# A change to a kernel

A Trainium2 kernel in raw Bass. Each change is traced through the code before it is run; then its result is given, and at the end why.

## The inputs

From the reference program:

~~~python
kernel_name = 'mk_xattn_ffn_d2_seqx_r8_87b434'
~~~

The reference program's inputs, by name, type and shape:

~~~text
x: float32 [32, 64, 512]
ctx_4096: float32 [32, 64, 512]
L0_xattn_Wq: float32 [512, 4096]
L0_xattn_bq: float32 [4096]
L0_xattn_Wkv: float32 [512, 2048]
L0_xattn_bkv: float32 [2048]
L0_xattn_Wo: float32 [4096, 512]
L0_xattn_bo: float32 [512]
L0_ffn_gate_w: float32 [512, 8]
L0_ffn_up_w: float32 [512, 1024]
L0_ffn_down_w: float32 [1024, 512]
L0_ffn_fc1_w: float32 [512, 256]
L0_ffn_fc2_w: float32 [256, 512]
L0_ffn_expert_w: float32 [256, 256]
L0_ffn_ln_gamma: float32 [512]
L0_ffn_ln_beta: float32 [512]
L1_xattn_wq: float32 [512, 512]
L1_xattn_wk: float32 [128, 512]
L1_xattn_wv: float32 [128, 512]
L1_xattn_wo: float32 [512, 512]
L1_xattn_ln_w: float32 [512]
L1_ffn_W_gate: float32 [512, 8]
L1_ffn_b_gate: float32 [8]
L1_ffn_W_e: float32 [8, 512, 512]
L1_ffn_b_e: float32 [8, 512]
~~~

## The kernel

This version passes the check below. Parts that the changes do not touch are left out, as marked.

~~~python
from contextlib import ExitStack
import concourse.bass as bass
from concourse import mybir
F32 = mybir.dt.float32
F16 = mybir.dt.float16
U32 = mybir.dt.uint32
ACT = mybir.ActivationFunctionType
ALU = mybir.AluOpType
AX = mybir.AxisListType
ds = bass.ds
P = 128
D = 512
KC = D // P
NTOK = 32 * 64
NT = NTOK // P
NC = 4
CH = NTOK // NC
TC = CH // P
BC = CH // 64
NG = 8
# ... lines 21 to 36 left out
def w(eng, sem, value):
    if not (isinstance(value, int) and value <= 0):
        eng.wait_ge(sem, value)
def build(nc, x, ctxT, wB, biasB, bo, up, down, small0, fc2, gam, bet, wq1, wkv1, wo1, lnw, we, be, bg, out):
    with ExitStack() as stack:
# ... lines 42 to 50 left out
        R2 = sb("R2", 21504)
# ... lines 52 to 55 left out
        yn = sb("yn", D, F32)
# ... lines 57 to 79 left out
        GW = 10240
# ... lines 81 to 119 left out
        x_in = [sem(f"x_in{c}") for c in range(NC)]
        const_in, gb_in, be_in, out_done = sem("const_in"), sem("gb_in"), sem("be_in"), sem("out_done")
        w_scaled, w_hi, w_lo = sem("w_scaled"), sem("w_hi"), sem("w_lo")
# ... lines 123 to 125 left out
        n_bn, n_mv, n_arg, n_ln, n_r0, n_a, n_a2, n_b, n_r = (sem("n_" + s) for s in "bn mv arg ln r0 a a2 b r".split())
        n_xn, n_hi, n_lo, n_turned, n_stored = (sem("n_" + s) for s in "xn hi lo turned stored".split())
# ... lines 128 to 133 left out
        u_mm, u_rel, u_sq, u_hi, u_lo = (sem("u_" + s) for s in "mm rel sq hi lo".split())
        g_mm, g_top, g_sum = sem("g_mm"), sem("g_top"), sem("g_sum")
        f_mm, f_rt, f_y, f_t, f_g, f_b, f_add = (sem("f_" + s) for s in "mm rt y t g b add".split())
# ... lines 137 to 141 left out
        b_t, b_tev, b_o, b_on, b_ohi, b_olo = (sem("b_" + s) for s in "t tev o on ohi olo".split())
        a_to, a_toev, a_y, a_add = (sem("a_" + s) for s in "to toev y add".split())
        r_mm, r_lg, r_top, r_idx, r_f, r_m1, r_m2, r_mask = (sem("r_" + s) for s in "mm lg top idx f m1 m2 mask".split())
# ... lines 145 to 154 left out
        def _(sp):
# ... lines 156 to 188 left out
            sp.wait_ge(bo_added, NT)
# ... lines 190 to 202 left out
            sp.wait_ge(w_lo, 48)
# ... lines 204 to 207 left out
            sp.wait_ge(out_done, 16 * NT)
        @block.gpsimd
        def _(pool):
# ... lines 211 to 217 left out
            def split(conv, src, hi, lo, scale=WS, row_scale=None):
# ... lines 219 to 226 left out
                g.tensor_scalar(hi, src, 1.0, 1.0, ALU.mult, ALU.mult).then_inc(w_hi, 1)
                pool.wait_ge(w_hi, conv + 1)
                g.tensor_tensor(lo, src, hi, ALU.subtract).then_inc(w_lo, 1)
# ... lines 230 to 236 left out
            def group_piece(k, slot, arrivals, par, j):
                alone(pool, raw_in[slot], arrivals * 16)
                off, n = ((0, 2048), (4096, 1024), (6144, 2048))[j]
                hi, lo = halves(R2, GW * par + off, n)
                split(k, raw[:, slot, 0:n], hi, lo)
            def add_bo(c):
                for t in range(c * TC, (c + 1) * TC):
                    pool.wait_ge(n_xn, t + 1)
                    g.tensor_tensor(X[:, t, :], X[:, t, :], bob, ALU.add).then_inc(bo_added, 1)
# ... lines 246 to 249 left out
            for h in range(2):
# ... lines 251 to 255 left out
                last.then_inc(w0_half if h == 0 else w_lo, 1)
# ... lines 257 to 264 left out
            pool.wait_ge(w_lo, 2)
# ... lines 266 to 282 left out
            with pool.Fori(0, 3) as i:
                for par in range(2):
                    pool.wait_ge(y_mm, i * 32 + 16 * (par + 1))
                    for j in range(3):
                        k = 3 * par + j
                        group_piece(i * 6 + 10 + k, k % 2, i * 3 + 5 + k // 2 + 1, par, j)
# ... lines 289 to 310 left out
            pool.wait_ge(n_lo, NT + TC)
            split(39, raw[:, 0, :], *halves(AW, 6144, 2048))
            for m, e in enumerate(EXPERT_ORDER):
                if m == 2:
                    pool.wait_ge(u_mm, 12 * NC)
                if m == 4:
                    pool.wait_ge(g_mm, NC)
                    g.memset(ks[:, :, :, 3, :], 0.0).then_inc(z_ready, 1)
                    g.memset(qs[:, :, 3, :], 0.0).then_inc(z_ready, 1)
                    pool.wait_ge(f_mm, 2 * NT)
                    pool.wait_ge(n_lo, 2 * NT + 1)
                    pool.wait_ge(z_ready, 3)
                    pool.wait_ge(w_lo, 44)
# ... lines 324 to 327 left out
            def add_experts(n):
                for e in range(1, NE):
# ... lines 330 to 332 left out
                    g.tensor_tensor(acc, acc, tmp[:, e % 2, :], ALU.add).then_inc(e_acc, 1)
                pool.wait_ge(e_acc, n * (NE - 1) + NE - 1)
                xt = X[:, ds(n, 1), :].rearrange("p a d -> p (a d)")
                g.tensor_tensor(xt, xt, acc, ALU.add).then_inc(x_done, 1)
            add_experts(0)
            with pool.Fori(1, NT) as n:
                add_experts(n)
        def newton(dve, s, k, n, sem_r0, sem_a, sem_a2, sem_b, sem_r):
# ... lines 341 to 346 left out
            nc.vector.tensor_scalar(a_, b_, -0.5, 1.5, ALU.mult, ALU.add).then_inc(sem_b, 1)
# ... lines 348 to 355 left out
        cbn = cstat[:, 0:24].rearrange("p (t k) -> p t k", t=TC)
        cmv = cstat[:, 24:32].rearrange("p (t k) -> p t k", t=TC)
        croot = cstat[:, 32:56]
        def chunk_stats(dve, c, tile):
            for t in range(TC):
                nc.vector.bn_stats(cbn[:, t, :], tile(t)).then_inc(n_bn, 1)
            chunk_var(dve, c)
        def chunk_var(dve, c):
            for t in range(TC):
                alone(dve, n_bn, c * TC + (t + 1))
                nc.vector.bn_aggr(cmv[:, t, :], cbn[:, t, :]).then_inc(n_mv, 1)
            dve.wait_ge(n_mv, c * TC + TC)
            nc.vector.tensor_scalar(croot[:, 0:TC], cmv[:, :, 1], EPS, None, ALU.add).then_inc(n_arg, 1)
# ... lines 369 to 372 left out
        def chunk_xn(dve, n, t, xt, buf):
            if t >= 2:
                dve.wait_ge(n_lo, n - 1)
            nc.vector.tensor_scalar(buf[:, t % 2, :], xt, cmv[:, t, 0:1], croot[:, 5 * TC + t:5 * TC + t + 1],
                                    ALU.subtract, ALU.mult).then_inc(n_xn, 1)
        def tile_lo(dve, n, par, src, turned=None):
            dve.wait_ge(n_hi, n + 1)
            w(dve, n_turned, n - 1 if turned is None else turned)
            nc.vector.tensor_tensor(xs[:, par, 1, :], src, xs[:, par, 0, :], ALU.subtract).then_inc(n_lo, 1)
        def tile_hi(act, n, par, src, turned=None):
            act.wait_ge(n_xn, n + 1)
            w(act, n_turned, n - 1 if turned is None else turned)
            nc.scalar.activation(xs[:, par, 0, :], src, ACT.Copy).then_inc(n_hi, 1)
        def tile_turn(pe, n, par, bank, stored):
            pe.wait_ge(n_lo, n + 1)
            w(pe, n_stored, stored)
            for sk in range(2 * KC):
                last = pe.transpose(banks16[bank][:, sk * P:(sk + 1) * P],
                                    xs[:, par, sk // KC, (sk % KC) * P:(sk % KC + 1) * P], ident)
            last.then_inc(n_turned, 1)
# ... lines 393 to 396 left out
        def norm_stats(dve, n, par, xt, rms=False):
            s = stat[:, 16 * par:16 * par + 16]
            nc.vector.bn_stats(s[:, 0:6], xt).then_inc(n_bn, 1)
            alone(dve, n_bn, n + 1)
            nc.vector.bn_aggr(s[:, 6:8], s[:, 0:6]).then_inc(n_mv, 1)
            dve.wait_ge(n_mv, n + 1)
            nc.vector.tensor_scalar(s[:, 8:9], s[:, 7:8], 1.0 + EPS if rms else 1.0, EPS * EPS if rms else EPS,
                                    ALU.mult, ALU.add).then_inc(n_arg, 1)
        def norm_root(act, n, par):
            root(act, stat[:, 16 * par + 8:16 * par + 14], 1, n - 24, n_arg, n_ln, n_r0)
        def norm_apply(dve, n, par, xt, buf):
            s = stat[:, 16 * par:16 * par + 16]
            newton(dve, s[:, 8:14], 1, n - 24, n_r0, n_a, n_a2, n_b, n_r)
            nc.vector.tensor_scalar(buf, xt, s[:, 6:7], s[:, 13:14], ALU.subtract, ALU.mult).then_inc(n_xn, 1)
        def attn_stat(n):
            return n * 2 + 30 if not isinstance(n, int) or n > 1 else 32 + n
        def ffn_stat(n):
            return n * 2 + 35 if not isinstance(n, int) or n < NT - 2 else 48 + n
        def attn_turn(n):
            return n * 2 + 31 if not isinstance(n, int) or n > 0 else 32
        def ffn_turn(n):
            return n * 2 + 34 if not isinstance(n, int) or n < NT - 1 else 63
        def n_is_first(n):
            return isinstance(n, int) and n == 0
        def has(n, back):
            return not isinstance(n, int) or 0 <= n - back < NT
        def x_tile(n):
            return X[:, n, :] if isinstance(n, int) else X[:, ds(n, 1), :].rearrange("p a d -> p (a d)")
        @block.tensor
        def _(pe):
            pe.wait_ge(id_ready, 1)
            for t in range(TC):
                tile_turn(pe, t, t % 2, 2 + t % 2, t - 1)
            def group3(dst, pairs, incs, last_needs=None):
                m = len(pairs) * len(PASSES)
                k = 0
                for a, b in pairs:
                    if k == m - len(PASSES) and last_needs is not None:
# ... lines 435 to 438 left out
                if incs is not None:
                    last.then_inc(incs, 1)
                return last
            def b_proj(s, c, par, j):
                n = s * 6 + j
                w(pe, p_lo, n - 1)
                if isinstance(s, int) and s < NC and j == 4:
                    pe.wait_ge(w_lo, 3 if s == 0 else s + 4)
                if j < 5:
                    W_ = WBq[par] if j < 4 else WBkv[par]
# ... lines 449 to 452 left out
                else:
                    for t in range(TC):
                        last = group3(banks[1][:, t * P:(t + 1) * P],
                                      [(lambda p, k=k: CT[:, c, p, k, t * P:(t + 1) * P],
                                        lambda p, k=k: WBkv[par][:, p, k, P:2 * P]) for k in range(KC)], None)
# ... lines 458 to 471 left out
            def b_pv(s, jb):
                pe.wait_ge(t_ev, s * 2 + jb // 2 + 1)
                if jb == 0:
                    pe.wait_ge(p_lo, s * 6 + 6)
                if jb >= 2:
                    pe.wait_ge(o_lo, s * 4 + jb - 1)
                out_v = banks[6 + jb % 2].rearrange("p (h b l) -> p h b l", h=HG, b=2)
                for bb in range(2):
                    b = 2 * jb + bb
                    for p in range(2):
                        last = pe.matmul(out_v[:, :, bb, :], V[:, b, p, :],
                                         PTb[:, b * 256:(b + 1) * 256], start=(p == 0), stop=(p == 1))
                last.then_inc(o_mm, 1)
            def b_out(s, par, t):
                pe.wait_ge(o_lo, s * 4 + t + 1)
                if t >= 2:
                    pe.wait_ge(y_add, s * 4 + t - 1)
                group3(banks[4 + t % 2], [(lambda p, h=h: oT[:, p, h, t * P:(t + 1) * P],
                                           lambda p, h=h: WBo[par][:, p, h, :]) for h in range(HG)], y_mm)
# ... lines 491 to 496 left out
            def ffn_job(c, q):
                kind, m = JOBS[q]
                if q >= 2:
                    bank_read(c, q - 2)
                if isinstance(c, int) and c == 0 and kind != UP:
                    pe.wait_ge(w_lo, 31 if kind == FC1 else 33)
                wt, src, n = {UP: (Wup, T1, KC), FC1: (Wfc1, T1, KC), EX: (Wex, xlT, 2)}[kind]
                if q == 5:
                    for t in range(TC):
                        mm = group3(banks[5][:, t * NE:(t + 1) * NE],
                                    [(lambda p, k=k: T1[:, p, k, t * P:(t + 1) * P],
                                      lambda p, k=k: Wg0[:, p, k, :]) for k in range(KC)], None)
                    mm.then_inc(g_mm, 1)
                    pe.wait_ge(u_lo, c * 12 + 4)
                group3(banks[q % 2], [(lambda p, k=k: wt[:, p, k, m * P:(m + 1) * P], lambda p, k=k: src[:, p, k, :])
                                      for k in range(n)], u_mm)
            def b_step(s, c, par, last, norm=None):
                def turn(t):
                    if norm is not None:
                        tile_turn(pe, norm + t, t % 2, 2 + t % 2, norm + t - 1)
                pe.wait_ge(p_lo, s * 6 + 5)
                b_scores(s, 0)
                b_scores(s, 1)
                if last:
                    for t in range(TC):
                        b_out(s - 1, par, t)
# ... lines 523 to 542 stand in the diff
                    if not last:
                        b_proj(*nxt, j)
                if not last and c == NC - 1:
                    pe.wait_ge(w_lo, group_ready(s))
# ... lines 547 to 551 left out
                b_pv(s, 0)
                b_pv(s, 1)
                proj(4)
                b_pv(s, 2)
                b_pv(s, 3)
                proj(5)
                for t in range(TC):
                    if not (isinstance(s, int) and s == NG * NC - 2):
                        b_out(s, par, t)
# ... lines 561 to 563 left out
                if norm is not None:
                    pe.wait_ge(n_stored, norm + TC)
            def group_ready(s):
                if isinstance(s, int):
                    return conv_of_group((s + 1) // NC, 2) + 1
                i, k = s_parts[0], s_parts[1]
                return i * 6 + (7 + 3 * (1 + (k + 1) // NC))
# ... lines 571 to 573 left out
            for j in range(6):
                if j == 2:
                    pe.wait_ge(w_lo, 1)
# ... lines 577 to 579 left out
                if j in (2, 3):
                    for t in (0, 1) if j == 2 else (2, 3):
                        tile_turn(pe, TC + t, t % 2, 2 + t % 2, TC + t - 1)
            pe.wait_ge(n_stored, 2 * TC)
            for s in range(NC):
                b_step(s, s, 0, False, (s + 2) * TC if s < 2 else None)
            with pe.Fori(0, 3) as i:
                for k in range(8):
                    s_parts[0], s_parts[1] = i, k
# ... lines 589 to 596 stand in the diff
                        pe.wait_ge(f_y, c * TC + t - 1)
                    bd, bf = (6, 7) if t % 2 == 0 else (2, 3)
                    tt = slice(t * P, (t + 1) * P)
                    if t == 0 and isinstance(c, int):
                        pe.wait_ge(w_lo, 36)
                    if t == 0:
                        pe.wait_ge(u_lo, c * 12 + 11)
                    group3(banks[bd], [(lambda p, k=k: hT[:, p, k, tt], lambda p, k=k: Wdn[:, p, k, :])
                                       for k in range(INT // P)], f_mm, (u_lo, c * 12 + 12) if t == 0 else None)
                    group3(banks[bf], [(lambda p, k=k: eoT[:, p, k, tt], lambda p, k=k: Wfc2[:, p, k, :])
                                       for k in range(2)], f_mm)
                    n = c * TC + NT + TC
                    if last and t == 0:
                        tile_turn(pe, 32, 0, 4, 32)
                    elif not last and t < 2:
                        for u in (2 * t, 2 * t + 1):
# ... lines 613 to 619 stand in the diff
            def project(n, ctx_t, tt):
                pe.wait_ge(n_stored, attn_turn(n) + 1)
                group3(banks[0], [(lambda p, k=k: tt[:, p, k, :], lambda p, k=k: Wq1[:, p, k, :]) for k in range(KC)], a_q)
                group3(banks[1][:, 0:256], [(lambda p, k=k: ctx_t(p, k), lambda p, k=k: Wkv1[:, p, k, :])
# ... lines 624 to 631 left out
            def turn_k(n):
                pe.wait_ge(a_kdup, n + 1)
                for g in range(NG):
# ... lines 635 to 660 left out
            def weigh_v(n, b):
                pe.wait_ge(b_tev, n * 2 + b + 1)
                if b == 1:
                    pe.wait_ge(b_on, n * 2 + 1)
                for blk in range(16):
                    g = blk % NG
                    for p in range(2):
                        last = pe.matmul(banks[6][:, blk * 16:(blk + 1) * 16], PT1[:, blk * P:(blk + 1) * P],
                                         V1[:, b, p, g * 16:(g + 1) * 16], start=(p == 0), stop=(p == 1))
                last.then_inc(b_o, 1)
# ... lines 671 to 686 left out
            def expert(n, e, tt):
                if isinstance(n, int) and n == 0:
                    pe.wait_ge(w_lo, 41 + EXPERT_ORDER.index(e))
                if not (isinstance(n, int) and n == 0 and e < 2):
# ... lines 691 to 693 left out
            def attn_step(n, buf, ctx_t):
                one, two, more = has(n, 1), has(n, 2), has(n, -1)
                scores(n, 0)
                if two:
                    expert(n - 2, 6, T2[buf])
                scores(n, 1)
                if two:
                    expert(n - 2, 7, T2[buf])
                if one:
                    tile_turn(pe, ffn_stat(n - 1), 0, 7, ffn_turn(n - 1))
                turn_p(n, 0)
# ... lines 705 to 722 stand in the diff
                if more:
                    turn_q(n + 1)
                if one:
                    expert(n - 1, 3, T2[1 - buf])
                if more:
# ... lines 728 to 730 left out
                if one:
                    expert(n - 1, 4, T2[1 - buf])
                    expert(n - 1, 5, T2[1 - buf])
            def ctx_tile(n):
                return lambda p, k: CT[:, n // TC, p, k, (n % TC) * P:(n % TC + 1) * P]
            pe.wait_ge(w_lo, 40)
# ... lines 737 to 742 left out
            pe.wait_ge(w_lo, 48)
# ... lines 744 to 748 left out
            for n in range(NT - 2, NT):
                attn_step(n, n % 2, ctx_tile(n + 1) if n < NT - 1 else None)
            n = NT - 1
            for e in (6, 7):
                expert(n - 1, e, T2[1 - n % 2])
            tile_turn(pe, ffn_stat(n), 0, 7, ffn_turn(n))
# ... lines 755 to 758 left out
        def _(act):
# ... lines 760 to 764 left out
            for t in range(TC):
                tile_hi(act, t, t % 2, xnB[:, t % 2, :])
# ... lines 767 to 771 left out
            def bias_col(g, a):
                return biases[:, ds(g + a, 1)] if not isinstance(g, int) else biases[:, g + a:g + a + 1]
            def proj_hi(s, g, j):
# ... lines 775 to 777 left out
                elif j == 4:
                    sc.activation(kT[:, 0, :], banks[0], ACT.Identity, bias=bias_col(g, 32)).then_inc(p_hi, 1)
                else:
                    v = banks[1].rearrange("p (t d) -> p t d", t=TC)
                    for odd in range(2):
                        for half in range(2):
                            last = sc.activation(V[64 * half:64 * half + 64, odd:BC:2, 0, :],
                                                 v[64 * odd:64 * odd + 64], ACT.Copy, scale=UN)
                    last.then_inc(p_hi, 1)
            def o_part(s, g, jb):
                alone(act, o_mm, s * 4 + jb + 1)
                sc.activation(oT[:, 0, :, jb * P:(jb + 1) * P], banks[6 + jb % 2].rearrange("p (h n) -> p h n", h=HG), ACT.Identity,
                              bias=bias_col(g, 40)).then_inc(o_hi, 1)
            def b_step(s, g, gn, last, norm=None):
# ... lines 792 to 794 left out
                def hi(t):
                    if norm is not None:
                        tile_hi(act, norm + t, t % 2, xnB[:, t % 2, :])
                def turned_x(t):
                    if norm is not None and norm < NT:
                        x_turned(norm + t, t)
                    elif norm is not None:
                        tile_store(act, norm + t, 2 + t % 2, T1[:, :, :, t * P:(t + 1) * P].rearrange("p s k n -> p (s k) n"))
# ... lines 803 to 812 left out
                if last:
                    chunk_root(act, norm // TC)
                    exp(0)
                    exp(1)
                    phi(0)
# ... lines 818 to 830 stand in the diff
                proj(0)
                phi(0)
                phi(1)
                proj(1)
# ... lines 835 to 837 left out
                if norm is not None:
                    chunk_root(act, norm // TC)
                proj(3)
                o_part(s, g, 0)
                o_part(s, g, 1)
                hi(0)
                proj(4)
                hi(1)
                o_part(s, g, 2)
                o_part(s, g, 3)
                proj(5)
                turned_x(0)
                hi(2)
                turned_x(1)
                hi(3)
                turned_x(2)
                turned_x(3)
# ... lines 855 to 857 left out
            tile_hi(act, 4, 0, xnB[:, 0, :])
            tile_hi(act, 5, 1, xnB[:, 1, :])
# ... lines 860 to 862 left out
            tile_hi(act, 6, 0, xnB[:, 0, :])
            x_turned(5, 1)
            tile_hi(act, 7, 1, xnB[:, 1, :])
# ... lines 866 to 870 left out
            for s in range(NC):
                b_step(s, 0, (s + 1) // NC, False, (s + 2) * TC if s < 2 else None)
            with act.Fori(0, 3) as i:
                for k in range(8):
                    b_step(i * 8 + (NC + k), i * 2 + (1 + k // NC), i * 2 + (1 + (k + 1) // NC), False)
            for s in range(28, 32):
                b_step(s, s // NC, (s + 1) // NC, s == 31, NT if s == 31 else None)
            act.wait_ge(y_mm, NG * NC * TC)
            def y_root(n):
                root(act, ystat[:, 8:14], 1, n, y_arg, y_ln, y_r0)
            def ffn_chunk(c, last):
                for q, (kind, m) in enumerate(JOBS):
                    act.wait_ge(u_mm, c * 12 + q + 1)
                    if kind == UP:
                        sc.activation(rel[:, m % 2, :], banks[q % 2], ACT.Relu, scale=UN).then_inc(u_rel, 1)
                        act.wait_ge(u_sq, c * 8 + m + 1)
                        sc.activation(hT[:, 0, m, :], h32, ACT.Copy).then_inc(u_hi, 1)
                    else:
                        dst = (xlT if kind == FC1 else eoT)[:, 0, m, :]
                        sc.activation(dst, banks[q % 2], ACT.Copy, scale=UN).then_inc(u_hi, 1)
                    if q == 0:
                        if not (isinstance(c, int) and c == 0):
                            y_root(c * TC - 1)
                    if q == 10:
                        if last:
                            norm_root(act, 32, 0)
                        else:
                            chunk_root(act, c + 5)
                n = c * TC + NT + TC
                def store(t):
                    tile_store(act, n + t, 4 + t % 2, T1[:, :, :, t * P:(t + 1) * P].rearrange("p s k n -> p (s k) n"))
                if last:
                    tile_hi(act, 32, 0, rel[:, 0, :])
                    tile_store(act, 32, 4, T2[1].rearrange("p s k n -> p (s k) n"))
                else:
                    tile_hi(act, n, 0, rel[:, 0, :])
                    tile_hi(act, n + 1, 1, rel[:, 1, :])
                for t in range(TC):
                    if t == 0 and not last:
                        store(0)
                        tile_hi(act, n + 2, 0, rel[:, 0, :])
                    if t < TC - 1:
                        y_root(c * TC + t)
                    if t == 0 and not last:
                        store(1)
                        tile_hi(act, n + 3, 1, rel[:, 1, :])
                    if t == 1 and not last:
                        store(2)
                        store(3)
            ffn_chunk(0, False)
            with act.Fori(1, NC - 1) as c:
                ffn_chunk(c, False)
            ffn_chunk(NC - 1, True)
            def norm_store(n, buf):
                tile_store(act, n, 7, T2[buf].rearrange("p s k n -> p (s k) n"))
# ... lines 926 to 932 left out
            def project_hi(n):
# ... lines 934 to 938 left out
                k = banks[1][:, 0:P].rearrange("p (g d) -> p g d", g=NG)
                sc.activation(ks[:, :, 0, 0, :], k, ACT.Copy)
                sc.activation(ks[:, :, 0, 1, :], k, ACT.Copy)
                for b in range(2):
                    for half in range(2):
                        last = sc.activation(V1[64 * half:64 * half + 64, b, 0, :],
# ... lines 945 to 968 left out
            def out_hi(n, b):
                act.wait_ge(b_on, n * 2 + b + 1)
                sc.activation(onh[:, b, 0, :], on32, ACT.Copy).then_inc(b_ohi, 1)
# ... lines 972 to 979 stand in the diff
                if one:
                    norm_store(ffn_turn(n - 1), 1 - buf)
                if two:
# ... lines 983 to 995 stand in the diff
                if more:
                    act.wait_ge(b_o, n * 2 + 2)
                    project_hi(n + 1)
# ... lines 999 to 1006 left out
                if has(n, -2):
                    tile_hi(act, attn_stat(n + 2), 1, yn, attn_turn(n + 1) + 1)
                if more:
# ... lines 1010 to 1012 left out
                if more:
                    turned_k(n + 1)
                norm_root(act, ffn_stat(n), 0)
                if one:
# ... lines 1017 to 1026 stand in the diff
                for k in range(2, 4):
                    attn_step(i * 2 + k, k % 2)
            for n in range(NT - 2, NT):
                attn_step(n, n % 2)
            n = NT - 1
            for e in (5, 6, 7):
                expert(n - 1, e)
            norm_store(ffn_turn(n), n % 2)
# ... lines 1035 to 1037 left out
        def _(dve):
# ... lines 1039 to 1041 left out
            def lo_of(n, t):
                tile_lo(dve, n, t % 2, xnB[:, t % 2, :])
            dve.wait_ge(x_in[0], 16)
            chunk_stats(dve, 0, x_tile)
            chunk_newton(dve, 0)
            for t in range(TC):
                xn_of(t, t, x_tile(t))
# ... lines 1049 to 1054 left out
            def bias_col(g, a):
                return biases[:, ds(g + a, 1)] if not isinstance(g, int) else biases[:, g + a:g + a + 1]
            def lo(dst, src, bias, hi, done):
                v.scalar_tensor_tensor(out=dst, in0=src, scalar=bias, in1=hi, op0=ALU.add, op1=ALU.subtract).then_inc(done, 1)
            def proj_lo(s, g, j):
# ... lines 1060 to 1062 left out
                elif j == 4:
# ... lines 1064 to 1067 left out
                        h = slice(64 * odd, 64 * odd + 64)
                        last = v.scalar_tensor_tensor(out=V[0:64, odd:BC:2, 1, :], in0=vv[h], scalar=UN,
                                                      in1=V[h, odd:BC:2, 0, :], op0=ALU.mult, op1=ALU.subtract)
                    last.then_inc(p_lo, 1)
# ... lines 1072 to 1078 stand in the diff
                def xnorm(t):
                    if norm is not None:
                        xn_of(norm + t, t, x_tile(first + t))
                def xlo(t):
                    if norm is not None:
                        lo_of(norm + t, t)
# ... lines 1085 to 1098 left out
                def prob(hf):
# ... lines 1100 to 1102 left out
                    v.tensor_reduce(sums, Eb[:, blocks(hf), :], AX.X, ALU.add).then_inc(s_sum, 1)
# ... lines 1104 to 1112 left out
                def olo(jb):
                    dve.wait_ge(o_hi, s * 4 + jb + 1)
                    cols = slice(jb * P, (jb + 1) * P)
                    lo(oT[:, 1, :, cols], banks[6 + jb % 2].rearrange("p (h n) -> p h n", h=HG), bias_col(g, 40),
                       oT[:, 0, :, cols], o_lo)
                def add(s, t):
                    dve.wait_ge(y_mm, s * 4 + t + 1)
                    if isinstance(s, int) and s < NC:
                        dve.wait_ge(bo_added, s * TC + t + 1)
                    xt = x_tile(((s if isinstance(s, int) else s_k[0]) % NC) * TC + t)
# ... lines 1123 to 1152 stand in the diff
                shift(0)
                shift(1)
                prob(0)
                proj(0)
# ... lines 1157 to 1160 left out
                stats()
                proj(2)
                proj(3)
                if norm is not None:
                    chunk_newton(dve, norm // TC)
                xnorm(0)
                xnorm(1)
                olo(0)
                olo(1)
# ... lines 1170 to 1172 left out
                olo(2)
                olo(3)
                proj(5)
                xnorm(2)
                for t in range(TC):
                    if not (isinstance(s, int) and s == NG * NC - 2):
                        add(s, t)
# ... lines 1180 to 1188 left out
            chunk_stats(dve, 1, lambda t: x_tile(TC + t))
            chunk_newton(dve, 1)
            xn_of(4, 0, x_tile(4))
            xn_of(5, 1, x_tile(5))
# ... lines 1193 to 1196 left out
            xn_of(6, 2, x_tile(6))
            lo_of(6, 2)
            xn_of(7, 3, x_tile(7))
# ... lines 1200 to 1202 left out
            for s in range(NC):
                b_step(s, 0, (s + 1) // NC, False, (s + 2) * TC if s < 2 else None)
            with dve.Fori(0, 3) as i:
                for k in range(8):
                    s_k[0] = k
                    b_step(i * 8 + (NC + k), i * 2 + (1 + k // NC), i * 2 + (1 + (k + 1) // NC), False)
            for s in range(28, 32):
                b_step(s, s // NC, (s + 1) // NC, s == 31, NT if s == 31 else None)
            dve.wait_ge(y_add, 128)
            dve.wait_ge(gb_in, 32)
            def y_stats(n):
                dve.wait_ge(f_y, n + 1)
                v.bn_stats(ystat[:, 0:6], yn).then_inc(y_bn, 1)
                alone(dve, y_bn, n + 1)
                v.bn_aggr(ystat[:, 6:8], ystat[:, 0:6]).then_inc(y_mv, 1)
                dve.wait_ge(y_mv, n + 1)
                v.tensor_scalar(ystat[:, 8:9], ystat[:, 7:8], EPS, None, ALU.add).then_inc(y_arg, 1)
            def y_norm(n):
                newton(dve, ystat[:, 8:14], 1, n, y_r0, y_a, y_a2, y_b, y_r)
                v.tensor_scalar(yn, yn, ystat[:, 6:7], ystat[:, 13:14], ALU.subtract, ALU.mult).then_inc(f_t, 1)
                dve.wait_ge(f_t, n + 1)
                v.tensor_tensor(yn, yn, gamb, ALU.mult).then_inc(f_g, 1)
            def y_add_to_x(n):
                dve.wait_ge(f_g, n + 1)
                v.tensor_tensor(yn, yn, betb, ALU.add).then_inc(f_b, 1)
                dve.wait_ge(f_b, n + 1)
                v.tensor_tensor(x_tile(n), x_tile(n), yn, ALU.add).then_inc(f_add, 1)
# ... lines 1230 to 1239 stand in the diff
                        else:
                            chunk_var(dve, c + 5)
                    if q == 6:
                        alone(dve, g_mm, c + 1)
# ... lines 1244 to 1247 left out
                        for t in range(TC):
                            mm = v.tensor_scalar(rsum[:, t:t + 1], m8[:, t * NE:t * NE + 1],
                                                 m8[:, t * NE + 1:t * NE + 2], UN2, ALU.add, ALU.mult)
# ... lines 1251 to 1264 left out
                m = c * TC + NT + TC
                def xnorm(t):
                    chunk_xn(dve, m + t, t, x_tile(c * TC + TC + t), rel)
                def xlo(t):
                    tile_lo(dve, m + t, t % 2, rel[:, t % 2, :])
                if last:
                    norm_apply(dve, 32, 0, x_tile(0), rel[:, 0, :])
                    tile_lo(dve, 32, 0, rel[:, 0, :])
# ... lines 1273 to 1280 left out
                for t in range(TC):
# ... lines 1282 to 1286 left out
                    v.scalar_tensor_tensor(out=yn, in0=banks[bd], scalar=UN, in1=h32, op0=ALU.mult, op1=ALU.add).then_inc(f_y, 1)
                    if t == TC - 1:
                        break
                    y_stats(n)
# ... lines 1291 to 1294 left out
                    y_norm(n)
                    y_add_to_x(n)
            ffn_chunk(0, False)
            with dve.Fori(1, NC - 1) as c:
                ffn_chunk(c, False)
            ffn_chunk(NC - 1, True)
            def mask_of(n):
                dve.wait_ge(r_mm, n + 1)
                v.scalar_tensor_tensor(out=lgt, in0=banks[7][:, 0:NE], scalar=UN, in1=bgb,
                                       op0=ALU.mult, op1=ALU.add).then_inc(r_lg, 1)
                alone(dve, r_lg, n + 1)
# ... lines 1306 to 1316 left out
                v.tensor_tensor(msk[:, 16:24], msk[:, 0:8], msk[:, 8:16], ALU.add).then_inc(r_mask, 1)
            def expert(n, e):
# ... lines 1319 to 1321 left out
                elif e > 2:
# ... lines 1323 to 1325 left out
                v.scalar_tensor_tensor(out=tmp[:, e % 2, :], in0=banks[2 + e % 2], scalar=UN, in1=beb[:, e, :],
                                       op0=ALU.mult, op1=ALU.add).then_inc(e_bias, 1)
# ... lines 1328 to 1331 left out
            def kv_lo(n):
                dve.wait_ge(a_kvhi, n + 1)
                v.tensor_tensor(ks[:, :, 0, 2, :], banks[1][:, 0:P].rearrange("p (g d) -> p g d", g=NG),
# ... lines 1335 to 1354 left out
            def row_sums(n, b):
                dve.wait_ge(b_exp, n * 2 + b + 1)
                v.tensor_reduce(smx[:, 16:32], E1, AX.X, ALU.add).then_inc(b_sum, 1)
# ... lines 1358 to 1368 left out
                                wide(smx[:, 32:48], 16), ALU.mult).then_inc(b_on, 1)
            def out_lo(n, b):
                dve.wait_ge(b_ohi, n * 2 + b + 1)
                v.tensor_tensor(onh[:, b, 1, :], on32, onh[:, b, 0, :], ALU.subtract).then_inc(b_olo, 1)
# ... lines 1373 to 1381 stand in the diff
                    expert(n - 2, 5)
                    expert(n - 2, 6)
                row_sums(n, 0)
                reciprocals(n, 0)
                probs_lo(n, 0)
# ... lines 1387 to 1392 stand in the diff
                probs_lo(n, 1)
                if one:
                    expert(n - 1, 0)
# ... lines 1396 to 1401 stand in the diff
                    norm_stats(dve, attn_stat(n + 2), 1, x_tile(n + 2), True)
                out_scale(n, 1)
                out_lo(n, 1)
                if more:
# ... lines 1406 to 1408 left out
                if more:
                    kv_lo(n + 1)
                if has(n, -2):
                    norm_apply(dve, attn_stat(n + 2), 1, x_tile(n + 2), yn)
                    tile_lo(dve, attn_stat(n + 2), 1, yn, attn_turn(n + 1) + 1)
# ... lines 1414 to 1416 left out
                xt = x_tile(n)
                v.scalar_tensor_tensor(out=xt, in0=banks[0], scalar=UN2, in1=xt, op0=ALU.mult, op1=ALU.add).then_inc(a_add, 1)
                alone(dve, a_add, n + 1)
                norm_stats(dve, ffn_stat(n), 0, xt, False)
                if one:
                    expert(n - 1, 4)
                norm_apply(dve, ffn_stat(n), 0, xt, yn)
            def ffn_lo(n):
# ... lines 1425 to 1435 stand in the diff
            with dve.Fori(2, NT - 2) as n:
                attn_step(n)
            attn_step(NT - 2)
            attn_step(NT - 1)
            ffn_lo(NT - 1)
            for e in (5, 6, 7):
                expert(NT - 2, e)
            mask_of(NT - 1)
            for e in range(NE):
                expert(NT - 1, e)
def kernel(**inputs):
# ... lines 1447 to 1453 left out
    ctxT = np.stack([rows(ctx[c * CH:(c + 1) * CH].T, KC) for c in range(NC)])
    Wq, Wkv, Wo = a["L0_xattn_Wq"], a["L0_xattn_Wkv"], a["L0_xattn_Wo"]
    wB = np.stack([np.concatenate([
        rows(Wq[:, g * 512:(g + 1) * 512], KC),
        rows(np.concatenate([Wkv[:, g * P:(g + 1) * P], Wkv[:, 1024 + g * P:1024 + (g + 1) * P]], 1), KC),
        rows(Wo[g * 512:(g + 1) * 512], HG)], 1) for g in range(NG)])
    biasB = np.concatenate([a["L0_xattn_bq"].reshape(32, P).T, a["L0_xattn_bkv"].reshape(16, P).T], 1)
    wo1 = a["L1_xattn_wo"].T.reshape(NG, 2, 2, HD1, D)
# ... lines 1462 to 1484 left out
~~~

## The check

Each version is built for the chip and then run in the instruction-level simulator with its race detector on. The run must end, and the outputs must be finite and agree with the reference within bounds. A version can fail by a data race, a semaphore race, a deadlock, NaN or inf, wrong values, a read of memory that it has not written, or a refusal by the build. The simulator fills memory that was never written with NaN and refuses most reads of bytes that still belong to an earlier tile.

## Change 1, to the kernel above

~~~diff
--- before.py
+++ after.py
@@ -523,20 +523,19 @@
                     pe.wait_ge(y_add, s * 4)
                     b_turn(s, 0)
                     b_turn(s, 1)
+                    b_pv(s, 0)
+                    b_pv(s, 1)
                     turn(0)
                     turn(1)
-                    b_pv(s, 0)
-                    b_pv(s, 1)
+                    b_pv(s, 2)
+                    b_pv(s, 3)
+                    b_out(s, par, 0)
+                    b_out(s, par, 1)
                     turn(2)
                     turn(3)
+                    b_out(s, par, 2)
+                    b_out(s, par, 3)
                     pe.wait_ge(n_stored, norm + TC)
-                    pe.wait_ge(w_lo, 30)
-                    ffn_job(0, 0)
-                    b_pv(s, 2)
-                    b_pv(s, 3)
-                    ffn_job(0, 1)
-                    for t in range(TC):
-                        b_out(s, par, t)
                     return
                 nxt = (s + 1, (c + 1) % NC, par if c < NC - 1 else 1 - par)
                 def proj(j):
@@ -589,8 +588,8 @@
                     b_step(i * 8 + (NC + k), k % NC, 1 - k // NC, False)
             for s in range(28, 32):
                 b_step(s, s % NC, 1, s == 31, NT if s == 31 else None)
-            def ffn_chunk(c, last, started=0):
-                for q in range(started, 12):
+            def ffn_chunk(c, last):
+                for q in range(12):
                     ffn_job(c, q)
                 for t in range(TC):
                     if t >= 2:
@@ -613,7 +612,8 @@
                             tile_turn(pe, n + u, u % 2, 4 + u % 2, n + (u - 1))
                 if not last:
                     pe.wait_ge(n_stored, n + TC)
-            ffn_chunk(0, False, started=2)
+            pe.wait_ge(w_lo, 30)
+            ffn_chunk(0, False)
             with pe.Fori(1, NC - 1) as c:
                 ffn_chunk(c, False)
             ffn_chunk(NC - 1, True)
@@ -705,18 +705,22 @@
                 if one:
                     gate(n - 1, T2[1 - buf])
                     expert(n - 1, 0, T2[1 - buf])
-                if more:
-                    w(pe, r_lg, n)
+                if more and not n_is_first(n):
+                    pe.wait_ge(r_lg, n)
                     tile_turn(pe, attn_stat(n + 1), 1, 7, attn_turn(n + 1))
                 weigh_v(n, 0)
                 if one:
                     expert(n - 1, 1, T2[1 - buf])
                 turn_p(n, 1)
+                if n_is_first(n):
+                    weigh_v(n, 1)
+                    tile_turn(pe, attn_stat(1), 1, 7, attn_turn(1))
                 if more:
                     project(n + 1, ctx_t, T2[buf])
                 else:
-                    w(pe, r_lg, n)
-                weigh_v(n, 1)
+                    pe.wait_ge(r_lg, n)
+                if not n_is_first(n):
+                    weigh_v(n, 1)
                 if one:
                     expert(n - 1, 2, T2[1 - buf])
                 turn_o(n)
@@ -818,13 +822,18 @@
                     phi(1)
                     turned(0)
                     turned(1)
-                    for half in range(2):
-                        for t in (2 * half, 2 * half + 1):
-                            hi(t)
-                        for t in (2 * half, 2 * half + 1):
-                            turned_x(t)
-                        for jb in (2 * half, 2 * half + 1):
-                            o_part(s, g, jb)
+                    hi(0)
+                    hi(1)
+                    o_part(s, g, 0)
+                    o_part(s, g, 1)
+                    turned_x(0)
+                    turned_x(1)
+                    o_part(s, g, 2)
+                    o_part(s, g, 3)
+                    hi(2)
+                    hi(3)
+                    turned_x(2)
+                    turned_x(3)
                     return
                 exp(0)
                 exp(1)
@@ -972,8 +981,6 @@
             def attn_step(n, buf):
                 one, two, more = has(n, 1), has(n, 2), has(n, -1)
                 exponentials(n, 0)
-                if n_is_first(n):
-                    tile_hi(act, attn_stat(1), 1, yn)
                 if two:
                     expert(n - 2, 5)
                     expert(n - 2, 6)
@@ -983,13 +990,19 @@
                     expert(n - 2, 7)
                 turned_p(n, 0)
                 exponentials(n, 1)
-                if more:
+                if n_is_first(n):
+                    y_root(NT - 1)
+                elif more:
                     norm_store(attn_turn(n + 1), buf)
                 out_hi(n, 0)
                 if one:
                     expert(n - 1, 0)
                     expert(n - 1, 1)
                 turned_p(n, 1)
+                if n_is_first(n):
+                    norm_root(act, attn_stat(1), 1)
+                    tile_hi(act, attn_stat(1), 1, yn)
+                    norm_store(attn_turn(1), buf)
                 if has(n, -2):
                     norm_root(act, attn_stat(n + 2), 1)
                 out_hi(n, 1)
@@ -1017,10 +1030,8 @@
                     expert(n - 1, 4)
                 tile_hi(act, ffn_stat(n), 0, yn, ffn_turn(n - 1) + 1 if one else 33)
             project_hi(0)
-            y_root(NT - 1)
             turned_q(0)
             turned_k(0)
-            norm_root(act, attn_stat(1), 1)
             for n in range(2):
                 attn_step(n, n % 2)
             with act.Fori(0, 6) as i:
@@ -1072,7 +1083,9 @@
             def b_step(s, g, gn, last, norm=None):
                 first = None if norm is None else norm % NT
                 def stats():
-                    if norm is not None:
+                    if isinstance(s, int) and s == NG * NC - 2:
+                        chunk_stats(dve, NC, x_tile)
+                    elif norm is not None:
                         if norm < NT:
                             dve.wait_ge(x_in[norm // TC], 16)
                         chunk_stats(dve, norm // TC, lambda t: x_tile(first + t))
@@ -1123,30 +1136,33 @@
                     v.scalar_tensor_tensor(out=xt, in0=banks[4 + t % 2], scalar=UN2, in1=xt,
                                            op0=ALU.mult, op1=ALU.add).then_inc(y_add, 1)
                 if last:
-                    stats()
                     shift(0)
+                    add(s - 1, 0)
                     shift(1)
                     prob(0)
-                    add(s - 1, 0)
+                    add(s - 1, 1)
                     prob(1)
                     plo(0)
                     plo(1)
-                    add(s - 1, 1)
+                    add(s - 1, 2)
+                    add(s - 1, 3)
                     chunk_newton(dve, norm // TC)
                     xnorm(0)
                     xnorm(1)
-                    add(s - 1, 2)
-                    add(s - 1, 3)
                     xlo(0)
                     xlo(1)
                     olo(0)
                     olo(1)
                     xnorm(2)
                     xnorm(3)
+                    olo(2)
+                    olo(3)
+                    add(s, 0)
                     xlo(2)
                     xlo(3)
-                    olo(2)
-                    olo(3)
+                    for t in range(1, TC):
+                        add(s, t)
+                    return
                     for t in range(TC):
                         add(s, t)
                     return
@@ -1230,10 +1246,10 @@
             def ffn_chunk(c, last):
                 first = isinstance(c, int) and c == 0
                 for q, (kind, m) in enumerate(JOBS):
-                    if q in (1, 2, 3) and not first:
-                        (y_stats, y_norm, y_add_to_x)[q - 1](c * TC - 1)
-                    if 5 <= q < 9 and not last:
-                        v.bn_stats(cbn[:, q - 5, :], x_tile(c * TC + TC + (q - 5))).then_inc(n_bn, 1)
+                    if q in (1, 5, 6) and not first:
+                        {1: y_stats, 5: y_norm, 6: y_add_to_x}[q](c * TC - 1)
+                    if 6 <= q < 10 and not last:
+                        v.bn_stats(cbn[:, q - 6, :], x_tile(c * TC + TC + (q - 6))).then_inc(n_bn, 1)
                     if q == 10:
                         if last:
                             norm_stats(dve, 32, 0, x_tile(0), True)
@@ -1373,9 +1389,6 @@
             def attn_step(n):
                 one, two, more = has(n, 1), has(n, 2), has(n, -1)
                 less_max(n, 0)
-                if n_is_first(n):
-                    norm_apply(dve, attn_stat(1), 1, x_tile(1), yn)
-                    tile_lo(dve, attn_stat(1), 1, yn)
                 if one:
                     ffn_lo(n - 1)
                 if two:
@@ -1387,6 +1400,9 @@
                 if two:
                     expert(n - 2, 7)
                 less_max(n, 1)
+                if n_is_first(n):
+                    y_stats(NT - 1)
+                    y_norm(NT - 1)
                 if one:
                     mask_of(n - 1)
                 row_sums(n, 1)
@@ -1396,6 +1412,11 @@
                 out_scale(n, 0)
                 out_lo(n, 0)
                 reciprocals(n, 1)
+                if n_is_first(n):
+                    y_add_to_x(NT - 1)
+                    norm_stats(dve, attn_stat(1), 1, x_tile(1), True)
+                    norm_apply(dve, attn_stat(1), 1, x_tile(1), yn)
+                    tile_lo(dve, attn_stat(1), 1, yn)
                 if one:
                     expert(n - 1, 1)
                 if has(n, -2):
@@ -1425,11 +1446,6 @@
                 tile_lo(dve, ffn_stat(n), 0, yn, ffn_turn(n - 1) + 1 if has(n, 1) else 33)
             q_lo(0)
             kv_lo(0)
-            y_stats(NT - 1)
-            y_norm(NT - 1)
-            y_add_to_x(NT - 1)
-            dve.wait_ge(f_add, NT)
-            norm_stats(dve, attn_stat(1), 1, x_tile(1), True)
             attn_step(0)
             dve.wait_ge(be_in, 16)
             attn_step(1)
~~~

### Trace

1. The hunks in order.
- PE last `b_step`: `b_pv`, `turn` and `b_out` are reordered, and both early `ffn_job` calls go (banks 2-7).
- PE `ffn_chunk`: `started` goes, and `pe.wait_ge(w_lo, 30)` now stands before chunk 0.
- PE `attn_step`: for n=0 the turn of tile 33 into bank 7 follows `weigh_v(0,1)`.
- ACT last `b_step`: order of `hi`, `turned_x`, `o_part`.
- ACT `attn_step`, three hunks: `y_root(15)`, `norm_root(33)`, `tile_hi(33)` and `norm_store(33)` move inside step 0.
- DVE `stats`: chunk 4 statistics move to s=30.
- DVE last `b_step`: new order of `add`, `xnorm`, `xlo`, `olo`.
- DVE `ffn_chunk`: y stages at q=1,5,6, and bn_stats at q=6..9.
- DVE `attn_step`: y work for tile 15 and norm 33 move in, and `dve.wait_ge(f_add, NT)` goes.

2. Is the s=30 statistic final data? `chunk_stats(dve, NC, x_tile)` reads X tiles 0..3. Chunk 0 of the last group is s=28, whose `add(s, t)` runs in b_step(28). Steps 29 and 30 touch tiles 4..11, and 30's add is deferred. Nothing else writes tiles 0..3, and DVE has passed many waits on its own later increments since. Counts: c=4 gives `alone(dve, n_bn, 17..20)`, then n_mv 20. s=31 does not call `stats()`, so there is one issue only. ACT `chunk_root(act, norm // TC)` with norm=16 uses c=4, so it agrees.

3. Last step s=31, start. PE issues both scores, then b_out(30,0..3). t=2 needs y_add 121, given by DVE `add(s - 1, 0)` after shift(0). t=3 needs 122, the add after prob(0), and prob(0) needs only the exponentials on ACT. PE then waits y_add 124. DVE adds 2 and 3 follow plo(1), which depends on ACT `phi(1)`, ahead of ACT's `turned(0)`. No cycle back to b_turn.

4. Middle of s=31. PE `b_pv(0)`, `b_pv(1)` wait t_ev 63, from ACT `turned(0)`. `turn(0)` needs n_lo 17 and n_stored 15. DVE xlo(0) waits n_hi 17, and ACT `hi(0)` waits n_xn 17, from xnorm(0). `turn(1)` needs n_lo 18 and n_stored 16. Could turn(1) overwrite a bank ACT still reads from b_turn(1)? The b_turn banks are left out, but hi(1) stands after `turned(1)` in ACT's FIFO, and n_lo 18 needs n_hi 18, so turned(1) is behind it either way. Then b_pv(2) needs o_lo 125: DVE olo(0) needs o_hi from `o_part(s, g, 0)`, which needs o_mm 125 from b_pv(0). That holds. b_pv(3) needs o_lo 126, from olo(1).

5. End of s=31. ACT `turned_x(0)`, `turned_x(1)` need n_turned 17, 18, issued before b_pv(2). DVE xnorm(2), xnorm(3) need n_lo 17, 18, already given. olo(2), olo(3) need o_part(2), (3), then `add(s, 0)` needs y_mm 125 from b_out(31,0), issued before turn(2). xlo(2) needs hi(2), which ACT reaches after o_part(3). turn(2) needs n_stored 17, turn(3) 18. b_out(2) needs y_add 125, from add(s,0); b_out(3) needs 126, from add(s,1) after xlo(3), which waits n_hi 20 only. Banks 4 and 5 are then free. Final n_stored 20 comes from turned_x(3). `for t in range(1, TC)` plus add(s,0) makes four adds, so y_add 128 is reached. The code after `return` is dead.

6. FFN start. Jobs 0 and 1 now run in `range(12)` after n_stored 20 and w_lo 30. Could pool's conversion 30 depend on a later job? The old PE waited for the same value before any FFN matmul, so conversions up to 30 need none. u_mm still counts twelve per chunk, and ACT's `c * 12 + q + 1` agrees.

7. DVE FFN order. For c=1: ACT does job 0, then y_root(3), needing y_arg 4. DVE gives it at q=1 before its job 1 work. y_norm(3) at q=5 waits y_r0, which ACT has posted before its own job 1. y_add_to_x(3) at q=6 waits f_g 4. yn and ystat are next written in the tile loop at the tail, after q=6. bn_stats at q=6..9 index `q - 6` = 0..3, tiles 8..11; these were not touched by y_add_to_x(3). `chunk_var` at q=10 follows all four. Chunk 2 shifts by four; chunk 3 issues none and uses norm_stats 32 on tile 0.

8. Attention step 0, cross-engine order.
- DVE does less_max(0,0), row_sums, probs_lo(0,0), less_max(0,1), y_stats(15), y_norm(15).
- ACT does exponentials(0,0), turned_p(0,0), exponentials(0,1), y_root(15). The root needs y_arg, given after less_max(0,1); exponentials(0,1) need less_max(0,1). No cycle.
- DVE then does row_sums(0,1), probs_lo(0,1) and out_scale(0,0), which needs PE weigh_v(0,0). PE no longer has the turn before it, and `weigh_v` waits only b_tev 1.
- ACT out_hi(0,0) gets b_on 1, out_lo gets b_ohi 1.

9. Tile 33. DVE y_add_to_x(15), norm_stats(33), norm_apply waits n_r0. ACT `norm_root(act, attn_stat(1), 1)` stands after turned_p(0,1), which needs PE turn_p(0,1), issued before any wait on n_lo 34. tile_hi(33) waits n_xn 34 and n_turned 32; tile_lo(33) waits n_hi 34. PE weigh_v(0,1) waits b_tev 2 and b_on 1, both available; the turn waits n_lo 34 and n_stored 33. norm_store(33) fills T2[0], and `project(1)` waits n_stored 34 and reads T2[0]. DVE out_scale(0,1) later takes b_o 2. Tile 34 follows 33 in every counter, and n_arg on ACT keeps that order.

10. Does the removed `dve.wait_ge(f_add, NT)` leave a stale read? The Trainium skill's Vector engine page says a same-engine read-after-write is unsafe without a wait or an intervening op. The next read is x_tile(1), written by f_add 2 back in chunk 0; the pending write is x_tile(15). DVE has since waited on its own later f_y and f_b increments. x_tile(15) is first read at step 13. yn is rewritten by norm_apply only after waits on later DVE results, and norm_apply(34) follows tile_lo(33), which waited for ACT's read.

11. Does y_norm(15), now later, meet an overwrite of gamb or betb? Their placement and SP's `be_in` load are left out. Pool's conversions after 40 wait on f_mm 32, n_lo 33 and z_ready 3 and could already overlap that work in the old order, so they give no new overlap. The SP load stays unseen; DVE waits be_in only after attn_step(0).

12. Steps n≥1: `more and not n_is_first(n)` keeps the r_lg wait and the turn; n=15 waits r_lg 15 as `w` did. ACT `elif more` keeps the store. Bank 7 at n=0 has no gate logits yet.

13. No cycle, missing order or wrong index was found. The riskiest access is norm_apply(34) rewriting yn while ACT may read tile 33 from it; `dve.wait_ge(n_hi, n + 1)` in `tile_lo` closes it. Remaining risk lies in unseen aliasing and the SP gates. The forecast is a pass.

Verdict before the run: it passes the check (chance of passing: 86 in 100).

### Result

The version passed the check.

## Why change 1 passed

A near version failed with a data race:

~~~text
RaceCondition: Single-core race (core 0)
READ(R2) without proper synchronization with prior op WRITE(R2) which is Pool instruction #111, but this READ is only synchronized with Pool instructions through #109.
Prior Instruction I-420 :  PL TensorScalarPtr out=[dt.float16@R2_set:[[21504, 128], [1, 2048]]] in=[dt.float32@R3_set:[[4096, 128], [1, 2048]], 1, 1] op0=AluOpType.mult reverse0=False op1=AluOpType.mult reverse1=False apply_transpose=False is_tensor_scalar_addr=False is_scalar_tensor_tensor=False is_tensor_tensor_scan=False negate_second_output=False  update:S[w_hi]++1
[cut]
~~~

From that version to this one:

~~~diff
--- before.py
+++ after.py
@@ -613,4 +613,5 @@
                 if not last:
                     pe.wait_ge(n_stored, n + TC)
+            pe.wait_ge(w_lo, 30)
             ffn_chunk(0, False)
             with pe.Fori(1, NC - 1) as c:
~~~

The easiest break was the removed `pe.wait_ge(w_lo, 30)`, which stood inside the last `b_step` before `ffn_job(0, 0)`. An UP job of chunk 0 has no weight wait of its own: `ffn_job` tests `c == 0 and kind != UP`. PE's previous printed wait for group weights is `group_ready(s)`. At i=2, k=7 it gives 2*6 + 7 + 3*(1 + 8//4) = 28, so conversions with index 28 and 29 are uncovered.

The new `pe.wait_ge(w_lo, 30)` before `ffn_chunk(0, False)` covers them. In `split`, Pool waits for `w_hi` before the subtraction that increments `w_lo`, so the wait covers both halves.

The near version lacks only that line. Its message names Pool instruction #111, a float16 write of 2048 elements into R2 that increments `w_hi`, which is a `hi` half. The read is ordered only through #109. The read is likely the first UP matmul on `Wup`; the message does not name it, and the layout of R2 is not printed. The deciding rule comes from the message and the code: a read on another engine, with no barrier between, needs a wait that covers the write, here by reaching the `w_lo` increment that follows it. A pass in the simulator says nothing further about the chip.

The trace in hindsight. The forecast was right. Step 6 decided it, but it tested the moved wait only for deadlock and never asked what an UP job reads without it; step 13 ranked yn riskiest instead.

False: step 1, early jobs at "banks 2-7": `banks[q % 2]` gives 0 and 1. Step 5, xlo(3) "waits n_hi 20 only": `tile_lo` also waits n_turned 18, met by turn(1). Step 11, "conversions after 40 wait on f_mm 32, n_lo 33 and z_ready 3": those waits stand under `m == 4`, before the conversion that brings w_lo to 45; those bringing it to 41 through 44 do not wait there.

Steps 4 and 11 touched left-out lines (b_turn's banks, SP's `be_in` load); the pass settles both for the simulator.

To carry over. When a job is moved out of a block together with its wait, find which jobs carry no wait of their own, and compare the last remaining weight count (here 28) with the count they need (30).
